# A change to a kernel

A Trainium2 kernel in Tile. Each change is traced through the code before it is run; then its result is given, and at the end why.

## The inputs

From the reference program:

~~~python
kernel_name = 'mk_adj_resnorm_d2_adj_512_871908'
def setup_inputs(seed: int = 0):
    np.random.seed(seed)
    _w = jnp.asarray
    def _rec_inputs():
        import jax
        import jax.numpy as jnp
        _gk = jax.random.key(seed)
        x = -0.001547 + 1.001 * jax.random.normal(jax.random.fold_in(_gk, 1), (128, 128, 512), jnp.float32)
        _a = jax.random.bernoulli(jax.random.fold_in(_gk, 2), 0.0625, (128, 128))
        _a = jnp.logical_or(_a, jnp.swapaxes(_a, -1, -2))
        _a = jnp.logical_or(_a, jnp.eye(128, dtype=bool))
        _af = _a.astype(jnp.float32)
        _af = _af * jax.random.uniform(jax.random.fold_in(_gk, 3), (128, 128), jnp.float32, 0.05, 0.237401)
        adj = _af
        return x, adj
    x, adj = _rec_inputs()
    def _L0_gnn_setup():
        import jax, jax.numpy as jnp
        import numpy as np
        key = jax.random.key(seed)
        k1, k2, k3, k4 = jax.random.split(key, 4)
        B, D, N = (4, 128, 512)
        scale = 1.0 / np.sqrt(2 * D)
        x = jax.random.normal(k1, (B, D, N), dtype=jnp.float32)
        W1 = jax.random.normal(k2, (D, D), dtype=jnp.float32) * scale
        W2 = jax.random.normal(k3, (D, D), dtype=jnp.float32) * scale
        b = jax.random.normal(k4, (D,), dtype=jnp.float32) * scale
        return {'x': x, 'W1': W1, 'W2': W2, 'b': b}
    _L0_gnn_all = _L0_gnn_setup()
    _L0_gnn_in = {k: v for k, v in _L0_gnn_all.items() if k in ('b', )}
    del _L0_gnn_all
    def _L1_gnn_setup():
        import jax, jax.numpy as jnp
        import numpy as np
        B, N, D, H = (16, 1025, 512, 8)
        LN_EPS = 1e-05
        def _make_mask(key, n):
            n_proto = n - 1
            adj = jax.random.bernoulli(key, 0.03, (n_proto, n_proto)).astype(jnp.float32)
            adj = jnp.clip(adj + adj.T + jnp.eye(n_proto, dtype=jnp.float32), 0.0, 1.0)
            mask = jnp.zeros((n, n), dtype=jnp.float32)
            mask = mask.at[0, :].set(1.0).at[:, 0].set(1.0)
            mask = mask.at[1:, 1:].set(adj)
            return mask
        key = jax.random.key(seed)
        ks = jax.random.split(key, 7)
        s = 1.0 / np.sqrt(D)
        return {'x': jax.random.normal(ks[0], (B, N, D), dtype=jnp.float32), 'w_qkv': jax.random.uniform(ks[1], (D, 3 * D), dtype=jnp.float32, minval=-s, maxval=s), 'w_proj': jax.random.uniform(ks[2], (D, D), dtype=jnp.float32, minval=-s, maxval=s), 'b_proj': jnp.zeros((D,), dtype=jnp.float32), 'ln_gamma': jnp.ones((D,), dtype=jnp.float32), 'ln_beta': jnp.zeros((D,), dtype=jnp.float32), 'attn_mask': _make_mask(ks[3], N)}
    _L1_gnn_all = _L1_gnn_setup()
    _L1_gnn_in = {k: v for k, v in _L1_gnn_all.items() if k in ('w_qkv', 'w_proj', 'b_proj', 'ln_gamma', 'ln_beta', )}
    del _L1_gnn_all
    return {
        "x": x,
        "adj": adj,
        "L0_gnn_b": _L0_gnn_in["b"],
        "L1_gnn_w_qkv": _L1_gnn_in["w_qkv"],
        "L1_gnn_w_proj": _L1_gnn_in["w_proj"],
        "L1_gnn_b_proj": _L1_gnn_in["b_proj"],
        "L1_gnn_ln_gamma": _L1_gnn_in["ln_gamma"],
        "L1_gnn_ln_beta": _L1_gnn_in["ln_beta"],
    }
~~~

## The kernel

This version passes the check below.

~~~python
from contextlib import ExitStack
import concourse.bass as bass
import concourse.tile as tile
from concourse import mybir
from concourse.masks import make_identity
from concourse._compat import with_exitstack
FP = mybir.dt.float32
AF = mybir.ActivationFunctionType
ALU = mybir.AluOpType
AX = mybir.AxisListType
H = 8
EPS = 1e-5
MASKED = -1e30
ORDER = ("p1", "p7", "p5", "p6", "p2", "p4", "p3")
B11, T1, B21, B22, T2, T3, T4, KEPT = range(8)
B12 = {"q": T1, "k": T1, "v": T1, "o": KEPT}
RIGHT = {"p1": B11, "p2": B21, "p3": B22, "p4": T4, "p5": T1, "p6": T2, "p7": T3}
BANK = {"p1": "a", "p2": "a", "p7": "c", "p4": "c", "p5": "d", "p3": "d", "p6": "b"}
@with_exitstack
def tile_adj_resnorm_d2(
    ctx: ExitStack,
    tc: tile.TileContext,
    x: bass.AP,
    adj: bass.AP,
    b0: bass.AP,
    w_qkv: bass.AP,
    w_proj: bass.AP,
    b_proj: bass.AP,
    ln_gamma: bass.AP,
    ln_beta: bass.AP,
    out: bass.AP,
):
    nc = tc.nc
    B, T, D = x.shape
    P = 128
    G = 4
    assert T == P and D == 512 and B % G == 0
    NG = B // G
    KC = D // P
    HD = D // H
    HP = H // 2
    scale = HD ** -0.5
    HT = 2 * P
    const = ctx.enter_context(tc.tile_pool(name="const", bufs=1))
    xpool = ctx.enter_context(tc.tile_pool(name="xpool", bufs=17))
    half = ctx.enter_context(tc.tile_pool(name="half", bufs=3))
    work = ctx.enter_context(tc.tile_pool(name="work", bufs=1))
    small = ctx.enter_context(tc.tile_pool(name="small", bufs=6))
    ps_b = ctx.enter_context(tc.tile_pool(name="ps_b", bufs=1, space=bass.MemoryType.PSUM))
    ps_2 = ctx.enter_context(tc.tile_pool(name="ps_2", bufs=1, space=bass.MemoryType.PSUM))
    ps_1 = ctx.enter_context(tc.tile_pool(name="ps_1", bufs=2, space=bass.MemoryType.PSUM))
    xt = {}
    def load_x(b):
        xt[b] = xpool.tile([P, D], FP, tag="xt", name=f"xt_{b}")
        nc.sync.dma_start(xt[b], x[b])
    adj_sb = const.tile([P, P], FP, name="adj_sb")
    b0_sb = const.tile([P, 1], FP, name="b0_sb")
    ident = const.tile([P, P], FP, name="ident")
    make_identity(nc, ident)
    mhalf = const.tile([P, 1], FP, name="mhalf")
    nc.vector.memset(mhalf, -0.5)
    W = {}
    def load_w(name, src):
        w = const.tile([P, 8 if name == "o" else 7, 2, HT], FP, name=f"w_{name}")
        W[name] = w
        s = src.rearrange("(h c p) (d f) -> h p d c f", p=P, c=2, d=2)
        for h in range(2):
            for d in range(2):
                nc.sync.dma_start(w[:, B12[name] if (h, d) == (0, 1) else 2 * h + d], s[h, :, d])
    def weight_sums(name, engines, first=0):
        w, b12 = W[name], B12[name]
        todo = [(T3, B22, b12), (T1, b12, B11), (T2, B22, T1), (T4, B21, T2)]
        for e, (o, i0, i1) in zip(engines, todo[first:]):
            e.tensor_tensor(w[:, o], w[:, i0], w[:, i1], op=ALU.subtract)
    def load_row(vec, name):
        t = const.tile([P, D], FP, name=name)
        nc.sync.dma_start(t, bass.AP(tensor=vec.tensor, offset=vec.offset, ap=[[0, P], [1, D]]))
        return t
    wsrc = {n: w_qkv[:, i * D : (i + 1) * D] for i, n in enumerate(("q", "k", "v"))}
    wsrc["o"] = w_proj
    nc.sync.dma_start(adj_sb, adj)
    load_x(0)
    load_x(1)
    nc.sync.dma_start(b0_sb, b0.rearrange("(p o) -> p o", o=1))
    for b in range(2, G + 2):
        load_x(b)
    load_w("q", wsrc["q"])
    load_w("k", wsrc["k"])
    beta_sb = load_row(ln_beta, "beta_sb")
    load_w("v", wsrc["v"])
    load_x(G + 2)
    load_x(G + 3)
    load_w("o", wsrc["o"])
    bproj_sb = load_row(b_proj, "bproj_sb")
    gamma_sb = load_row(ln_gamma, "gamma_sb")
    adjT_ps = ps_1.tile([P, P], FP, tag="ps1", name="adjT_ps")
    nc.tensor.transpose(adjT_ps, adj_sb, ident)
    adjT = const.tile([P, P], FP, name="adjT")
    nc.scalar.copy(adjT, adjT_ps)
    mask = const.tile([P, P], FP, name="mask")
    mask_b = mask[:, None, :].to_broadcast([P, H, P])
    def stats(src, name):
        st = small.tile([P, 6], FP, tag="bnst", name=f"st_{name}")
        nc.vector.bn_stats(st, src)
        mv = small.tile([P, 2], FP, tag="mv", name=f"mv_{name}", bufs=8)
        nc.vector.bn_aggr(mv, st)
        return mv
    def rstd_of(mv, name):
        r = small.tile([P, 1], FP, tag="rstd", name=f"rstd_{name}", bufs=8)
        nc.gpsimd.tensor_scalar(r, mv[:, 1:2], EPS, None, op0=ALU.add)
        nc.gpsimd.tensor_tensor(r, r, mhalf, op=ALU.pow)
        return r
    norm0 = {}
    pa0 = {}
    def layer0_conv(b, ps=None):
        pa0[b] = ps_1.tile([P, D], FP, tag="ps1", name=f"pa_{b}") if ps is None else ps
        nc.tensor.matmul(pa0[b], adjT, xt[b], start=True, stop=True)
    def layer0_stats(b):
        mv = stats(xt[b], f"0_{b}")
        norm0[b] = mv, rstd_of(mv, f"0_{b}")
    def layer0_shift(b, eng=None):
        eng = eng or nc.gpsimd
        mv, rstd = norm0[b]
        r = small.tile([P, 1], FP, tag="r", name=f"r_{b}")
        nc.vector.tensor_reduce(r, pa0.pop(b), AX.X, ALU.max)
        eng.tensor_scalar(r, r, b0_sb, 0.0, op0=ALU.add, op1=ALU.max)
        m = small.tile([P, 1], FP, tag="m", name=f"m_{b}")
        eng.tensor_tensor(m, mv[:, 0:1], r, op=ALU.add)
        sh = small.tile([P, 1], FP, tag="sh", name=f"sh_{b}")
        eng.tensor_scalar(sh, r, m, rstd, op0=ALU.subtract, op1=ALU.mult)
        norm0[b] = rstd, sh
    def layer0_norm(b):
        rstd, sh = norm0.pop(b)
        nc.scalar.activation(xt[b], xt[b], AF.Identity, bias=sh, scale=rstd)
    xT = {}
    def transpose_x(b):
        h, j = b // 2, b % 2
        if h not in xT:
            xT[h] = half.tile([P, KC, HT], FP, tag="xT", name=f"xT_{h}")
        pt = ps_1.tile([P, KC, P], FP, tag="ps1", name=f"ptx_{b}")
        for c in range(KC):
            nc.tensor.transpose(pt[:, c, :], xt[b][:, c * P : (c + 1) * P], ident)
        nc.scalar.copy(xT[h][:, :, j * P : (j + 1) * P], pt)
    def add_beta(b):
        nc.gpsimd.tensor_tensor(xt[b], xt[b], beta_sb, op=ALU.add)
    lefts = {}
    def left_blocks(key, h0, h1):
        lefts[key] = {"p1": h0[:, 0:2, :], "p2": h0[:, 2:4, :], "a21": h1[:, 0:2, :], "p4": h1[:, 2:4, :]}
    def left_sums(key):
        s = lefts[key]
        def make(p, tag, i0, i1, op, bufs=1):
            s[p] = work.tile([P, 2, HT], FP, tag=tag, name=f"{tag}_{key[0]}{key[1]}", bufs=bufs)
            nc.vector.tensor_tensor(s[p], s[i0], s[i1], op=op)
        make("p7", "s3", "p1", "a21", ALU.subtract)
        make("p5", "s1", "a21", "p4", ALU.add)
        make("p6", "s2", "p5", "p1", ALU.subtract)
        make("p3", "s4", "p2", "p6", ALU.subtract, bufs=2)
    class Block:
        def __init__(self, name, w, left, transposed, dst):
            self.name, self.w, self.left, self.transposed = name, W[w], left, transposed
            self.dst = dst
            self.bank, self.t = {}, {}
        def tmp(self, n):
            self.t[n] = work.tile([P, 2, HT], FP, tag=f"b{n}", name=f"b{n}_{self.name}")
            return self.t[n]
        def multiply(self, p):
            bank, first = BANK[p], BANK[p] not in self.bank
            if first:
                self.bank[bank] = ps_b.tile([P, 2, HT], FP, tag=f"bank_{bank}", name=f"ps{bank}_{self.name}")
            ps, a, w = self.bank[bank], self.left[p], self.w[:, RIGHT[p]]
            for c in range(2):
                cs = slice(c * P, (c + 1) * P)
                for kc in range(2):
                    lhsT, rhs = (w[:, kc, cs], a[:, kc, :]) if self.transposed else (a[:, kc, cs], w[:, kc, :])
                    nc.tensor.matmul(
                        ps[:, c, :], lhsT, rhs, start=(first and c == 0 and kc == 0),
                        stop=(c == 1 and kc == 1), skip_group_check=True,
                    )
        def step(self, p):
            self.multiply(p)
            bank, t = self.bank, self.t
            add = lambda o, i0, i1: nc.vector.tensor_tensor(o, i0, i1, op=ALU.add)
            if p == "p1":
                nc.scalar.copy(self.tmp("t1"), bank["a"])
            elif p == "p7":
                nc.scalar.copy(self.tmp("t7"), bank["c"])
            elif p == "p5":
                add(self.tmp("t57"), bank["d"], t["t7"])
            elif p == "p6":
                add(self.tmp("u2"), bank["b"], t["t1"])
                add(self.dst(1, 1), t["t57"], t["u2"])
            elif p == "p2":
                nc.scalar.copy(self.dst(0, 0), bank["a"])
            elif p == "p4":
                add(self.dst(1, 0), bank["c"], t["u2"])
            elif p == "p3":
                add(self.dst(0, 1), bank["d"], t["u2"])
    qT, kT, vv, oT, oo = {}, {}, {}, {}, {}
    def qk_block(name, store, g):
        for h in (2 * g, 2 * g + 1):
            store[h] = half.tile([P, KC, HT], FP, tag="qkv", name=f"{name}T_{h}", bufs=8)
        dst = lambda t, d: store[2 * g + t][:, 2 * d : 2 * d + 2, :]
        return Block(f"{name}{g}", name, lefts["x", g], True, dst)
    def row_block(name, w, store, left, g, tag, bufs):
        for h in (2 * g, 2 * g + 1):
            store[h] = half.tile([P, 2, D], FP, tag=tag, name=f"{name}_{h}", bufs=bufs)
        dst = lambda t, d: store[2 * g + t][:, :, d * HT : (d + 1) * HT]
        return Block(f"{name}{g}", w, left, False, dst)
    E = {}
    def scores(b):
        h, j = b // 2, b % 2
        ts = slice(j * P, (j + 1) * P)
        psc = ps_2.tile([P, 2, HP, P], FP, tag="ps2", name=f"psc_{b}")
        for hp in range(HP):
            for s in range(2):
                rs = slice(s * HD, (s + 1) * HD)
                nc.tensor.matmul(psc[:, s, hp, :], qT[h][rs, hp, ts], kT[h][rs, hp, ts], start=True, stop=True)
        e = work.tile([P, H, P], FP, tag="e", name=f"e_{b}", bufs=2)
        nc.vector.scalar_tensor_tensor(
            e, psc.rearrange("p s a m -> p (s a) m"), scale, mask_b, op0=ALU.mult, op1=ALU.add,
        )
        nmax = small.tile([P, H], FP, tag="nmax", name=f"nmax_{b}", bufs=2)
        nc.vector.tensor_reduce(nmax, e, AX.X, ALU.max, negate=True)
        E[b] = e, nmax
    def exps(b):
        e, nmax = E[b]
        sums = small.tile([P, H], FP, tag="sums", name=f"sums_{b}", bufs=2)
        for j in range(H):
            nc.scalar.activation(
                e[:, j, :], e[:, j, :], AF.Exp, bias=nmax[:, j : j + 1], accum_out=sums[:, j : j + 1],
            )
        E[b] = e, sums
    def normalize(b):
        e, sums = E[b]
        rsum = small.tile([P, H], FP, tag="rsum", name=f"rsum_{b}", bufs=2)
        nc.vector.reciprocal(rsum, sums)
        nc.vector.tensor_tensor(e, e, rsum[:, :, None].to_broadcast([P, H, P]), op=ALU.mult)
    eT = {}
    def transpose_e(b):
        e, _ = E.pop(b)
        ppt = ps_2.tile([P, H, P], FP, tag="ps2", name=f"ppt_{b}")
        for j in range(H):
            nc.tensor.transpose(ppt[:, j, :], e[:, j, :], ident)
        eT[b] = work.tile([P, H, P], FP, tag="eT", name=f"eT_{b}")
        nc.scalar.copy(eT[b], ppt)
    def attend(b):
        h, j = b // 2, b % 2
        if j == 0:
            oT[h] = half.tile([P, KC, HT], FP, tag="oT", name=f"oT_{h}")
        et = eT.pop(b)
        pav = ps_1.tile([P, HP, P], FP, tag="ps1", name=f"pav_{b}")
        for hp in range(HP):
            for s in range(2):
                hd = 2 * hp + s
                nc.tensor.matmul(
                    pav[s * HD : (s + 1) * HD, hp, :], vv[h][:, j, hd * HD : (hd + 1) * HD],
                    et[:, s * HP + hp, :], start=True, stop=True,
                )
        nc.scalar.copy(oT[h][:, :, j * P : (j + 1) * P], pav)
    F, PO = {}, {}
    def end1(b):
        o = oo[b // 2][:, b % 2, :]
        nc.vector.tensor_tensor(o, PO.pop(b, o), bproj_sb, op=ALU.add)
        mv = stats(o, f"1_{b}")
        F[b] = mv, rstd_of(mv, f"1_{b}")
    def end2(b):
        o = oo[b // 2][:, b % 2, :]
        mv, rstd = F[b]
        t = work.tile([P, D], FP, tag="t", name=f"t_{b}", bufs=2)
        y = xt[b]
        nc.vector.scalar_tensor_tensor(t, o, mv[:, 0:1], gamma_sb, op0=ALU.subtract, op1=ALU.mult)
        nc.vector.tensor_tensor(y, o, y, op=ALU.add)
        nc.vector.scalar_tensor_tensor(y, t, rstd, y, op0=ALU.mult, op1=ALU.add)
        mv2 = stats(y, f"2_{b}")
        rstd2 = rstd_of(mv2, f"2_{b}")
        sh = small.tile([P, 1], FP, tag="sh2", name=f"sh2_{b}")
        nc.gpsimd.tensor_scalar(sh, mv2[:, 0:1], rstd2, -1.0, op0=ALU.mult, op1=ALU.mult)
        F[b] = rstd2, sh
    def end3(b):
        rstd2, sh = F.pop(b)
        y = xt.pop(b)
        nc.scalar.activation(y, y, AF.Identity, bias=sh, scale=rstd2)
        nc.sync.dma_start(out[b], y)
    def plain_o(b):
        h, j = b // 2, b % 2
        if h not in oo:
            oo[h] = half.tile([P, 2, D], FP, tag="o", name=f"o_{h}")
        po = ps_1.tile([P, D], FP, tag="ps1", name=f"po_{b}")
        for d in range(2):
            for kc in range(KC):
                w = W["o"][:, ((B11, KEPT), (B21, B22))[kc // 2][d], kc % 2]
                nc.tensor.matmul(
                    po[:, d * HT : (d + 1) * HT], oT[h][:, kc, j * P : (j + 1) * P], w,
                    start=(d == 0 and kc == 0), stop=(d == 1 and kc == KC - 1), skip_group_check=True,
                )
        PO[b] = po
    events = []
    def at(i, k, f, *a):
        events.append(((i, k), len(events), f, a))
    def x_sums(g):
        left_blocks(("x", g), xT[2 * g], xT[2 * g + 1])
        left_sums(("x", g))
    def o_sums(g):
        left_blocks(("o", g), oT[2 * g], oT[2 * g + 1])
        left_sums(("o", g))
    def block_at(make, places):
        box = []
        at(places[0][0], places[0][1] - 0.5, lambda: box.append(make()))
        for i, k, p in places:
            at(i, k, lambda p=p: box[0].step(p))
    in_slot = lambda i, order=ORDER: [(i, k, p) for k, p in enumerate(order)]
    first_tail = B - G
    for b in range(B):
        g, j = b // G, b % G
        if b < first_tail:
            at(b, 1.1, scores, b)
            at(b, 2.1, exps, b)
            at(b, 5.1, normalize, b)
        if b + 1 < first_tail:
            at(b + 1, 3.1, transpose_e, b)
            at(b + 1, 5.2, attend, b)
        if g >= 1:
            pre = G * (g - 2) + 2 + j
            if b >= 2 * G:
                at(pre - 2, 6.1, load_x, b)
            if b >= G + 2:
                at(pre - 1, 2.2, layer0_conv, b)
            early = b == G
            at(pre - 1 + early, 2.3, layer0_stats, b)
            at(pre - 1 + early, 2.4, layer0_shift, b)
            at(pre, 0.1 + 3 * early, layer0_norm, b)
            at(pre, 4.1, transpose_x, b)
            at(pre, 5.3, add_beta, b)
        post = G * (g + 1) + 2 + j
        if post < first_tail:
            at(post, 0.2, end1, b)
            at(post, 3.2, end2, b)
            at(post, 6.2, end3, b)
    v_block = lambda g: row_block("v", "v", vv, lefts["x", g], g, "qkv", 8)
    o_block = lambda g: row_block("o", "o", oo, lefts["o", g], g, "o", 3)
    for g in range(NG):
        if g >= 1:
            at(G * (g - 1) + 1, 6.3, x_sums, g)
        order = ORDER if g else ("p1", "p2", "p7", "p5", "p6", "p4", "p3")
        block_at(lambda g=g: qk_block("q", qT, g), in_slot(G * (g - 1) + 2, order))
        block_at(lambda g=g: qk_block("k", kT, g), in_slot(G * (g - 1) + 3))
        places = in_slot(G * g)
        if g == 0:
            places = [(i // 7, i % 7, p) for i, p in zip((0, 2, 4, 6, 7, 9, 11), ORDER)]
        if g < NG - 1:
            block_at(lambda g=g: v_block(g), places)
        if g < NG - 2:
            at(G * (g + 1), 6.3, o_sums, g)
            block_at(lambda g=g: o_block(g), in_slot(G * (g + 1) + 1))
    def tail():
        a, b, c, d = range(B - 4, B)
        s, t, u, w = range(B - 8, B - 4)
        v = v_block(NG - 1)
        v.step("p1"); end1(s - 2); v.step("p7"); scores(a); exps(a); v.step("p5")
        v.step("p6"); end2(s - 2); transpose_e(w); v.step("p2"); normalize(a); attend(w)
        end1(s - 1); v.step("p4"); v.step("p3"); o_sums(NG - 2); end3(s - 2)
        o = o_block(NG - 2)
        transpose_e(a); o.step("p1"); scores(b); exps(b); end2(s - 1); attend(a)
        o.step("p7"); plain_o(a); o.step("p5"); normalize(b); transpose_e(b); end3(s - 1)
        end1(a); o.step("p6"); scores(c); exps(c); attend(b); end2(a); o.step("p2"); o.step("p4")
        normalize(c); plain_o(b); transpose_e(c); end3(a); o.step("p3"); end1(b); scores(d); exps(d)
        attend(c); end1(s); end2(b); plain_o(c); end2(s); normalize(d); end3(b); end1(c)
        transpose_e(d); end3(s); end1(t); end2(c); attend(d); end3(c); end2(t); end1(u); end3(t)
        plain_o(d); end2(u); end1(w); end3(u); end1(d); end2(w); end3(w); end2(d); end3(d)
    at(first_tail, 0, tail)
    V, GP = nc.vector, nc.gpsimd
    for b, bank in enumerate("abcd"):
        layer0_conv(b, ps_b.tile([P, D], FP, tag=f"bank_{bank}", name=f"pa_{b}"))
    start_ps = ps_2.tile([P, 2, D], FP, tag="ps2", name="start_ps")
    for b in range(3):
        layer0_stats(b)
    layer0_shift(0, V)
    layer0_norm(0)
    transpose_x(0)
    layer0_conv(G, start_ps[:, 0])
    layer0_shift(1, V)
    layer0_norm(1)
    transpose_x(1)
    layer0_conv(G + 1, start_ps[:, 1])
    layer0_stats(3)
    layer0_shift(2, V)
    layer0_norm(2)
    layer0_shift(3, V)
    layer0_norm(3)
    weight_sums("q", [GP, GP, V, V])
    V.tensor_scalar(mask, adj_sb, 0.0, MASKED, op0=ALU.is_equal, op1=ALU.mult)
    xT[1] = half.tile([P, KC, HT], FP, tag="xT", name="xT_1")
    left_blocks(("x", 0), xT[0], xT[1])
    at(-2, 0.1, transpose_x, 2)
    at(-2, 0.2, transpose_x, 3)
    at(-2, 0.3, left_sums, ("x", 0))
    at(-2, 3.3, lambda: [add_beta(b) for b in range(G)])
    at(-2, 3.5, weight_sums, "k", [GP, GP, GP, GP])
    at(-1, 3.5, weight_sums, "v", [GP, GP, GP, GP])
    at(0, 4.5, weight_sums, "o", [GP, GP, GP, GP])
    for _, _, f, a in sorted(events, key=lambda e: e[:2]):
        f(*a)
    last = {}
    for i in list(nc.cur_bb.bb.instructions):
        if i.engine in last:
            tc.add_manual_dep(
                i, last[i.engine],
                mybir.DependencyInfo(mybir.DependencyClass.NoSync, mybir.DependencyReason.DATA),
                reason="order",
            )
        last[i.engine] = i.name
_INS = [
    "x", "adj", "L0_gnn_b", "L1_gnn_w_qkv", "L1_gnn_w_proj", "L1_gnn_b_proj",
    "L1_gnn_ln_gamma", "L1_gnn_ln_beta",
]
def kernel(**inputs):
    import numpy as _np
    import concourse.bacc as _bacc
    import concourse.tile as _tile
    from concourse.bass_utils import run_bass_kernel_spmd as _run
    nc = _bacc.Bacc("TRN2", target_bir_lowering=False, num_devices=1)
    arrays, args = {}, []
    for name in _INS:
        a = _np.ascontiguousarray(inputs[name])
        arrays[f"in_{name}_dram"] = a
        args.append(nc.dram_tensor(f"in_{name}_dram", a.shape, mybir.dt.from_np(a.dtype), kind="ExternalInput").ap())
    args.append(nc.dram_tensor("out_dram", inputs["x"].shape, FP, kind="ExternalOutput").ap())
    with _tile.TileContext(nc) as tc:
        tile_adj_resnorm_d2(tc, *args)
    r = _run(nc, [arrays], core_ids=[0])
    return r.results[0]["out_dram"]
~~~

## The check

Each version is built for the chip and then run in the instruction-level simulator with its race detector on. The run must end, and the outputs must be finite and agree with the reference within bounds. A version can fail by a data race, a semaphore race, a deadlock, NaN or inf, wrong values, a read of memory that it has not written, or a refusal by the build. The simulator fills memory that was never written with NaN and refuses most reads of bytes that still belong to an earlier tile. Tile gives a tile its slot at its first write; tiles of one tag take their slots in the order in which the code first writes them, while other ready work may be reordered; a deadlock over slots is found when the kernel is built.

## Change 1, to the kernel above

~~~diff
--- before.py
+++ after.py
@@ -269,7 +269,7 @@
         t = work.tile([P, D], FP, tag="t", name=f"t_{b}", bufs=2)
         y = xt[b]
         nc.vector.scalar_tensor_tensor(t, o, mv[:, 0:1], gamma_sb, op0=ALU.subtract, op1=ALU.mult)
-        nc.vector.tensor_tensor(y, o, y, op=ALU.add)
+        (nc.gpsimd if b >= B - 2 * G else nc.vector).tensor_tensor(y, o, y, op=ALU.add)
         nc.vector.scalar_tensor_tensor(y, t, rstd, y, op0=ALU.mult, op1=ALU.add)
         mv2 = stats(y, f"2_{b}")
         rstd2 = rstd_of(mv2, f"2_{b}")
@@ -319,6 +319,9 @@
         if b + 1 < first_tail:
             at(b + 1, 3.1, transpose_e, b)
             at(b + 1, 5.2, attend, b)
+        elif b + 1 == first_tail:
+            at(b, 5.6, transpose_e, b)
+            at(b, 6.6, attend, b)
         if g >= 1:
             pre = G * (g - 2) + 2 + j
             if b >= 2 * G:
@@ -332,10 +335,15 @@
             at(pre, 4.1, transpose_x, b)
             at(pre, 5.3, add_beta, b)
         post = G * (g + 1) + 2 + j
-        if post < first_tail:
+        if g < NG - 3:
             at(post, 0.2, end1, b)
             at(post, 3.2, end2, b)
             at(post, 6.2, end3, b)
+        elif g == NG - 3:
+            post = G * (g + 1) + 2 + j // 2
+            at(post, 0.2 + j % 2 * 3, end1, b)
+            at(post, 2.2 + j % 2 * 3, end2, b)
+            at(post, 4.2 + j % 2 * 2, end3, b)
     v_block = lambda g: row_block("v", "v", vv, lefts["x", g], g, "qkv", 8)
     o_block = lambda g: row_block("o", "o", oo, lefts["o", g], g, "o", 3)
     for g in range(NG):
@@ -355,18 +363,18 @@
     def tail():
         a, b, c, d = range(B - 4, B)
         s, t, u, w = range(B - 8, B - 4)
+        o_sums(NG - 2)
+        o = o_block(NG - 2)
+        o.step("p1"); o.step("p7"); scores(a); exps(a); o.step("p5"); o.step("p6"); normalize(a)
+        scores(b); exps(b); o.step("p2"); o.step("p4"); transpose_e(a); normalize(b); o.step("p3")
         v = v_block(NG - 1)
-        v.step("p1"); end1(s - 2); v.step("p7"); scores(a); exps(a); v.step("p5")
-        v.step("p6"); end2(s - 2); transpose_e(w); v.step("p2"); normalize(a); attend(w)
-        end1(s - 1); v.step("p4"); v.step("p3"); o_sums(NG - 2); end3(s - 2)
-        o = o_block(NG - 2)
-        transpose_e(a); o.step("p1"); scores(b); exps(b); end2(s - 1); attend(a)
-        o.step("p7"); plain_o(a); o.step("p5"); normalize(b); transpose_e(b); end3(s - 1)
-        end1(a); o.step("p6"); scores(c); exps(c); attend(b); end2(a); o.step("p2"); o.step("p4")
-        normalize(c); plain_o(b); transpose_e(c); end3(a); o.step("p3"); end1(b); scores(d); exps(d)
-        attend(c); end1(s); end2(b); plain_o(c); end2(s); normalize(d); end3(b); end1(c)
-        transpose_e(d); end3(s); end1(t); end2(c); attend(d); end3(c); end2(t); end1(u); end3(t)
-        plain_o(d); end2(u); end1(w); end3(u); end1(d); end2(w); end3(w); end2(d); end3(d)
+        v.step("p1"); end1(s); v.step("p7"); end2(s); v.step("p5"); end1(t); v.step("p6"); end3(s)
+        v.step("p2"); end2(t); v.step("p4"); end1(u); v.step("p3"); end3(t)
+        scores(c); exps(c); attend(a); end2(u); transpose_e(b); plain_o(a); end1(w); end3(u)
+        normalize(c); end1(a); attend(b); scores(d); exps(d); end2(w); plain_o(b); end3(w); end1(b)
+        transpose_e(c); end2(a); normalize(d); end3(a); attend(c); end2(b)
+        plain_o(c); end1(c); end3(b); transpose_e(d); attend(d); end2(c); plain_o(d); end1(d); end3(c)
+        end2(d); end3(d)
     at(first_tail, 0, tail)
     V, GP = nc.vector, nc.gpsimd
     for b, bank in enumerate("abcd"):
~~~

### Trace

1. The hunks, with B=128, G=4, NG=32, first_tail=124.
- Hunk 1: in `end2` the add `y = o + y` goes to GpSimd for b >= 120; operands `oo[h]` (tag "o") and `xt[b]`.
- Hunk 2: for b=123, `transpose_e` at (123,5.6) and `attend` at (123,6.6); tags ps2, eT (1 slot), ps1, oT, e.
- Hunk 3: `end1/2/3` keep their places for g < 29; for g=29 (b=116..119) they are packed into slots 122 and 123; tags mv, rstd, t, sh2, o, xt.
- Hunk 4: the tail is reordered, o block 30 first, v block 31 second; tags qkv (8), o (3), oT (3), e (2), eT (1), ps1 (2), ps2 (1), bank_a..d, s1..s4, bt1, bt7, bt57, bu2. No new tag or size.

2. Hunk 1. Is any operand in PSUM? `o = oo[b // 2][:, b % 2, :]` comes from pool `half`, `y` from `xpool`; both SBUF, fp32. For b=124..127 the PSUM tile `po` is read in `end1` by `nc.vector`, which writes `o` before `end2`. The Trainium skill, "GPSIMD Engine Reference", warns that consecutive Pool instructions are no barrier between cores; this add works per partition, and its reader `scalar_tensor_tensor(y, t, rstd, y)` is on VectorE, behind a semaphore Tile generates. GpSimd neighbours are `rstd_of` before and after; each depends only on instructions traced earlier.

3. The closing loop chains each engine in trace order, with load and store DMAs on sync. A slot wait is therefore safe when the old tile's last accessor is traced before the new tile's first write. A cycle needs a last accessor traced later. The tags taken up below are tested on that.

4. Hunk 2, slot 123 in order: scores(123) 1.1, exps 2.1, transpose_e(122) 3.1, normalize(123) 5.1, attend(122) 5.2, transpose_e(123) 5.6, attend(123) 6.6. eT_123 follows attend(122), the last reader of eT_122. ppt_123 follows the copy out of ppt_122 at 3.1. attend(123) has j=1, writing the second half of oT[61], and reads vv[61], written in slot 120. The tail no longer contains transpose_e(w) or attend(w), so each runs once.

5. Hunk 3. g=28 gives post=118..121 as before. For g=29:
- b=116: (122,0.2), (122,2.2), (122,4.2).
- b=117: (122,3.2), (122,5.2), (122,6.2).
- b=118, 119: the same in slot 123.
o block 29 runs in slot G·30+1=121, so oo[58], oo[59] are complete before. Each triple is in order. At most two batches are open: mv (8), rstd (8), sh2 (6) suffice, and t is freed inside `end2`. The removed tail calls for s-2=118 and s-1=119 are covered here.

6. Tag "o", 3 slots. On entering the tail oo[58], oo[59] are dead. `o.step("p6")` first writes dst(1,1)=oo[61], `p2` writes oo[60]. `plain_o(a)` creates oo[62], first written by end1(a): three live at most. oo[63] is first written by end1(c); oo[60] died at end2(t), oo[61] at end2(w), both earlier. Enough slots.

7. Tag "qkv", 8 slots: does moving v after o starve it? Live at the tail: qT[62,63], kT[62,63] (slots 122, 123), and vv[60,61], last read by attend(123) at (123,6.6). v block 31 adds vv[63] at p6 and vv[62] at p2. Even counting all: 4+2+2=8. In slot 123 itself, k31 writes kT[63] at k=3 with q61, k61 dead after scores(123); the live set is v60 or v61, q62, q63, k62, k63, below 8.

8. Tag "oT", 3 slots. `o_sums(30)` reads oT[60], oT[61], complete after (123,6.6). oT[62] is written at attend(a), oT[63] at attend(c), both after o.step("p3"). Free slots exist.

9. The left sums. `make` gives s3, s1, s2 the pool's single slot (`bufs=1`) and s4 two. x_sums(31) is at (G·30+1, 6.3) = (121,6.3), writing s3_x31, s1_x31, s2_x31, s4_x31. Their readers are q block 31 (slot 122), k block 31 (slot 123) and v block 31, through `lefts["x", g]`. In the passing tail all seven v steps precede `o_sums(NG - 2)`: `v.step("p4"); v.step("p3"); o_sums(NG - 2)`.

10. In steady state the same order holds: x_sums(g) at (4g-3, 6.3), v block g in slot 4g ending with p3 at k=6, o_sums(g-1) at (4g, 6.3), o block in slot 4g+1, next x_sums at (4g+1, 6.3). s3_x is dead after v's p7 before s3_o is written. The single slot alternates cleanly.

11. In the new tail the first line is `o_sums(30)`. Its first instruction, VectorE `tensor_tensor(s3_o30, ...)`, needs the one s3 slot. That slot holds s3_x31, whose last reader is the matmuls of `v.step("p7")`, traced after the whole o block. Can TensorE reach them? TensorE is chained in trace order: o.step("p1"), then o.step("p7"), whose matmuls read `self.left["p7"]` = s3_o30, then much later v.step("p7"). So:
- write of s3_o30 waits for the release of s3_x31;
- release waits for v p7's matmuls;
- v p7 waits, through the "order" edges, for o p7's matmuls;
- o p7 waits for the write of s3_o30.
The cycle is closed.

12. Would it open without the manual edges? v p7 writes bank_c (1 slot), first written earlier in code by o p7, and tiles of one tag are first written in code order; psc_v31 of bank c comes after o's bank c tile, which needs s3_o30. The cycle stands by a second route. s1 and s2 repeat it with p5 and p6; s4, with two slots, holds s4_x31 and s4_o30 together without trouble.

13. Remaining tail order. e (2 slots): e_a, e_b live; transpose_e(a) frees e_a before scores(c); transpose_e(b) precedes scores(d). eT (1): eT_a read by attend(a) before transpose_e(b); attend(b) before transpose_e(c); attend(c) before transpose_e(d). ps1 (2): pav_a, po_a; end1(a) frees po_a before attend(b); po_b freed by end1(b) before attend(c). ps2: each tile is emptied within its function. attend(a) follows all v steps; every end1/end2/end3 for 120..127 appears once, in order. No fault in these.

14. Weighing. The one fault is the slot cycle of steps 11 and 12 on tags s3, s1, s2; it holds on every schedule, since the x31 sums must outlive the o30 sums in one-slot tags. A deadlock over slots is found at build, ahead of any simulation, so no value or race fault can be met first. The forecast is a deadlock reported when the kernel is built.

Verdict before the run: it deadlocks (chance of passing: 2 in 100).

### Result

The version deadlocked.

~~~text
DeadlockException: Deadlock detected!
Tile s3_o30_18301 (needed by I-18302, InstTensorTensor from kernel.py::153) is waiting for a slot of tag 's3' of pool 'work' (bufs=1); all of that tag's slots are held by s3_x31_17995.
If the tiles on a line above must be live at the same time, raise bufs= for their tag or give some of them another tag.
  line 436, in kernel: with _tile.TileContext(nc) as tc:
~~~

## Trying a fix

Step 11 found this fault: `s3_o30` is refused because `s3_x31` holds the only `s3` slot (`bufs=1`) for the later v `p7`. The `s1` and `s2` tags repeat it. After the o block, v needs fresh sums from `xT[62]` and `xT[63]`, which costs no SBUF.

~~~diff
--- before.py
+++ after.py
@@ -368,5 +368,7 @@
         o.step("p1"); o.step("p7"); scores(a); exps(a); o.step("p5"); o.step("p6"); normalize(a)
         scores(b); exps(b); o.step("p2"); o.step("p4"); transpose_e(a); normalize(b); o.step("p3")
-        v = v_block(NG - 1)
+        left_blocks(("v", NG - 1), xT[2 * NG - 2], xT[2 * NG - 1])
+        left_sums(("v", NG - 1))
+        v = row_block("v", "v", vv, lefts["v", NG - 1], NG - 1, "qkv", 8)
         v.step("p1"); end1(s); v.step("p7"); end2(s); v.step("p5"); end1(t); v.step("p6"); end3(s)
         v.step("p2"); end2(t); v.step("p4"); end1(u); v.step("p3"); end3(t)
~~~

The x31 sums now end with k block 31 in slot 123, before `o_sums(NG - 2)`; the new v31 sums follow the last o step. Each single slot thus passes on in trace order, and `s4` keeps two. No later `xT` tile exists, so the sources survive, and the values are the same. PSUM, `qkv`, `o` and `oT` counts stay as traced. The remaining risk is a fault that the build failure hid. Chance of passing: 93 in 100.

The patched version passed the check.

The pass confirms that the change builds and runs correctly once v block 31 has sums of its own; the patched version was not run on a chip. The patch cures the slot cycle and keeps every hunk. It adds four VectorE instructions in the tail, three subtractions and one addition. A second slot for `s3`, `s1` and `s2` would also remove the cycle, but it needs three more 2 KiB tiles per partition. The tiles of `const`, `xpool`, `half` and `work` already take 202 KiB per partition without the `[P, 1]` tiles and the pool `small`. Three more would make 208 KiB, about all that the Trainium skill's page "SBUF — State Buffer" gives as usable, so they may not fit; that was not tried.

## Why change 1 failed

The rule comes from the code and the message: a tile cannot take a one-slot tag while the last reader of the tile that holds it depends on the new tile, here through the engine order. Before the change, `v.step("p4"); v.step("p3"); o_sums(NG - 2)` put every v step before the first write of the o sums, so each slot was free in time.

On a chip. The build stops while the instructions are being ordered, so no program exists and nothing reaches a chip.

The trace in hindsight. Step 11 decided it, with step 9's fact that `s3` has one slot and v block 31 still reads its tile. Step 7 is false in "vv[60,61], last read by attend(123)": `attend(123)` reads vv[61] only, vv[60] was last read by `attend(121)` in slot 122, and both are dead when the tail starts. The bound of 8 still holds. Step 2 is false for b=125 in "GpSimd neighbours are `rstd_of` before and after": the GpSimd instruction before the add in `end2(b)` is the `tensor_scalar` that writes `sh` in `end2(a)`. This does not bear on the deadlock. Step 12's second route, without the manual edges, and its repeats on `s1` and `s2` were not tested alone: the message reports `s3` only, and the patched version renews all the sums at once.

To carry over. When a reordering swaps two phases that draw tiles from the same tag, and the tag has too few slots for both, list the last reader of the tile that must give up its slot. If it is traced after the first write of the tile that needs the slot, check whether it waits, directly or through engine order or another slot, for that new tile; if it does, the build deadlocks.
